# A change to a kernel

A Trainium2 kernel in raw Bass. Each change is traced through the code before it is run; then its result is given, and at the end why.

## The inputs

From the reference program:

~~~python
kernel_name = 'mk_gnn_preln_d1_gnn_r32_9c816e'
~~~

The reference program's inputs, by name, type and shape:

~~~text
x: float32 [3125, 128]
src: int32 [103125]
dst: int32 [103125]
edge_attr_16: float32 [103125, 16]
L0_gnn_W1: float32 [5, 256, 256]
L0_gnn_B1: float32 [5, 256]
L0_gnn_BNW: float32 [5, 256]
L0_gnn_BNB: float32 [5, 256]
L0_gnn_W2: float32 [5, 128, 256]
L0_gnn_B2: float32 [5, 128]
L0_gnn_EW: float32 [5, 128, 16]
L0_gnn_EB: float32 [5, 128]
~~~

## The kernel

This version passes the check below. Parts that the changes do not touch are left out, as marked.

~~~python
import concourse.bass as bass
from concourse import mybir
from contextlib import ExitStack
P = 128
N_NODES, D = 3125, 128
N_EDGES, EDGE_F = 103125, 16
HID = 2 * D
LAYERS = 5
EPS = 1e-5
NODE_TILES = -(-N_NODES // P)
LAST_ROWS = N_NODES - (NODE_TILES - 1) * P
REC = 1 + EDGE_F
GW = 3
SG = 6
SC = SG * GW
COLS = 25 * 7 * SC
STRIPS = COLS // SC
GROUPS = COLS // GW
CHUNKS = 7
CW = COLS // CHUNKS
CSTRIPS = CW // SC
WIN_G = P
WIN = 2 * P
STEP = 8
AW = NODE_TILES * GW
AP = AW + 1
SLOTS = 2
DST_SLOTS = 2
CNT_BANKS = 3
FIRSTS = -(-N_EDGES // WIN) - 1
LIN = (FIRSTS + 1) * WIN
PAIRS = LIN + WIN
FAR = 1 << 20
STRIPS0, GB = 10, 126
BLOCK0 = STRIPS0 * SG
BLOCKS = 1 + -(-(GROUPS - BLOCK0) // GB)
KEYG = BLOCK0 + (BLOCKS - 1) * GB
CHUNK_GROUPS = GROUPS // CHUNKS
OV = 2
KEYS = KEYG + OV * CHUNKS
ROW_TILES = 33
RUN = 11
TILES = ROW_TILES * NODE_TILES
STEPS = -(-(-(-N_EDGES // P)) // RUN)
DW = 40
# ... lines 46 to 51 stand in the diff
PAD_TILES = TILES + NODE_TILES
BATCHES = PAD_TILES // BATCH
UNITS = -(-NODE_TILES // 4)
UW = 4 * P
TERMS = 6
SK = TERMS * REC
PIECES = 2
UPPER = 64
LW = 504
# ... lines 61 to 65 left out
FIRST_UNITS = 4
# ... lines 67 to 71 left out
F32, BF16, FP16, I32 = mybir.dt.float32, mybir.dt.bfloat16, mybir.dt.float16, mybir.dt.int32
AX = mybir.AxisListType
W1A, W2T, B1, BNW, BNB, B2 = 0, 256, 512, 514, 516, 518
# ... lines 75 to 86 stand in the diff
SPARE_ROWS, LO_AT = 6, 2250
AGG0_AT, AGG0_SPAN = 68, 106
class Steps:
    def __init__(self, engine, sem, base=0):
        self.engine, self.sem, self.base, self.n = engine, sem, base, 0
    def then(self, ins):
        self.n += 1
        ins.then_inc(self.sem, 1)
        self.engine.wait_ge(self.sem, self.base + self.n)
def in_block(b):
    return BLOCK0 if b == 0 else GB
# ... lines 98 to 116 left out
def overflow_at(c):
    return OV_AT[c] + sum(at < OV_AT[c] for at in OV_AT)
def window_of(i, q):
# ... lines 120 to 125 stand in the diff
    return HALVES.index((c, h))
def ln_tiles(u, at):
    return range(2 * (u - at), min(2 * (u - at) + 2, NODE_TILES)) if at <= u else ()
# ... lines 129 to 135 stand in the diff
        def sem(name):
            return whole.enter_context(nc.semaphore(name))
        def sb(ctx, name, shape, dt):
            return ctx.enter_context(nc.sbuf_tensor(name, shape, dt))
        banks = [whole.enter_context(nc.psum_tensor(f"bank{i}", [P, 512], F32)) for i in range(8)]
        adj_t = sb(whole, "adj", [P, NODE_TILES * COLS], BF16)
# ... lines 142 to 145 left out
        agg0 = h1[:, 1, :]
        s6 = sb(whole, "edge_sums", [SK, COLS], BF16)
        cst = sb(whole, "const_rows", [P, C_COLS], F32)
        wp = sb(whole, "weights", [P, WP_COLS], F32)
        mp = h1[:, 0, COLS - MP_COLS:COLS]
        ident_pad = sb(whole, "ident", [P, 2 * SC + P], BF16)
        ident = ident_pad[:, SC:SC + P]
# ... lines 153 to 214 left out
        with ExitStack() as ctx:
# ... lines 216 to 228 left out
            ones = sb(ctx, "ones", [P, 1], F32)
# ... lines 230 to 246 left out
            lo_oh = [carve(PAIR * SG * P), h1[:, 1, LO_AT:LO_AT + PAIR * SG * P // 2].bitcast(BF16)]
            a_oh = [carve(PAIR * SG * AP) for _ in range(SLOTS)]
# ... lines 249 to 255 stand in the diff
            piece = agg0[0:SK, at:at + CW // 2].bitcast(BF16)
            at += CW // 2
            iota_d = agg0[:, at:at + DW]
            assert at + DW <= 4 * CW and LO_AT >= 5 * CW
            at = LO_AT + PAIR * SG * P // 2
            ov_st = agg0[:, at:at + OV * AW // 2].bitcast(BF16)
            assert at + OV * AW // 2 <= COLS
            words = adj_t[:, :].bitcast(I32).rearrange("p (k w) -> p k w", k=NODE_TILES)
# ... lines 264 to 285 left out
            def a_st(b):
                return adj[0:in_block(b), 2 * b + 1, STAGE + 5 * WIN_G:STAGE + 6 * WIN_G]
            def less_st(b):
                return wordsf[0:in_block(b), 2 * b + 1, s0:s0 + FIRSTS]
            def within_st(b):
                return wordsf[0:in_block(b), 2 * b + 1, s0 + WIN_G:s0 + WIN_G + WIN]
            first_i = words[:, 2 * BLOCKS, s0:s0 + FIRSTS]
# ... lines 293 to 298 stand in the diff
            tab = wordsf[:, :, TAB_AT // 2:TAB_AT // 2 + ROW_TILES]
            x_st = wordsf[:, :, X_AT // 2:X_AT // 2 + D]
            attr_i = wordsf[:, :, ATTR_AT // 2:ATTR_AT // 2 + ROW_TILES * REC]
# ... lines 302 to 309 left out
            s_lidx = sem("row_indices_made")
# ... lines 311 to 329 left out
            s_attr = [sem(f"attr_rows{m}_loaded") for m in range(len(ATTR_PARTS))]
            s_x = sem("x_loaded")
            s_zero = sem("x_pad_zeroed")
            s_diag_m = sem("piece_matrices_made")
            s_oh = sem("onehots_made")
# ... lines 335 to 340 stand in the diff
            s_stk = sem("stack_written")
            s_pc = sem("stack_piece_out")
# ... lines 343 to 358 left out
            cnt_ps, att_ps, stack_ps, agg0_ps = banks[0:CNT_BANKS], banks[3:5], banks[5], banks[6:8]
# ... lines 360 to 363 left out
            def equal(out, values, key, n, j):
                pairs = values[:, 0:n].rearrange("p (c t) -> p c t", t=2)
                return nc.vector.tensor_tensor(out.rearrange("p (j c t) -> p j c t", j=j, t=2),
                                               pairs.unsqueeze(1).to_broadcast([P, j, n // 2, 2]),
                                               key.unsqueeze(2).to_broadcast([P, j, n // 2, 2]), ALU.is_equal)
            def agg0_products(k, c, bank, stop):
                for s in pieces_of(k):
                    last = nc.tensor.matmul(bank[:, 0:CW], hp[:, k, s, :], adj[:, k, ds(c * CW, CW)],
# ... lines 372 to 378 stand in the diff
                                        skip_group_check=True)
            def stacked_out(out, w):
                return nc.scalar.activation(out, stack_ps[0:SK, 0:w], ACT.Identity, bias=cst[0:SK, PLUS1:PLUS1 + 1])
            with nc.Block() as block:
                @block.sync
                def _(sp):
                    sp.dma_start(first_i, first.partition_broadcast(P)).then_inc(s_first, 16)
                    at = 0
                    for h in range(2):
                        n = DST_ROWS[h] * ROW_TILES
                        sp.dma_start(dst_st(h), dst_win[:, at:at + n]).then_inc(s_dst, 16)
                        at += n
                    def attr_rows(m):
                        a, b = ATTR_PARTS[m]
                        sp.dma_start(attr_i[:, a:b, :],
                                     attr[:, a * ROW_TILES * REC:b * ROW_TILES * REC].rearrange(
# ... lines 395 to 400 stand in the diff
                    attr_rows(2)
                    sp.wait_ge(s_zero, 1)
# ... lines 403 to 408 left out
                    sp.dma_start(wp[:, :], wpack[0]).then_inc(l_wp, 16)
                    sp.dma_start(mp, mpack[0]).then_inc(l_mp, 16)
                    sp.wait_ge(s_start, BLOCKS)
# ... lines 412 to 435 left out
                def _(pool):
# ... lines 437 to 497 left out
                    for u in range(STRIPS):
                        if u == PICK_AT:
                            pool.wait_ge(s_step, 3 * SPARE_ROWS)
# ... lines 501 to 508 left out
                    pool.wait_ge(s_ov, OV * CHUNKS)
                @block.vector
                def _(dve):
# ... lines 512 to 517 stand in the diff
                        V.tensor_tensor(dst_oh[:, i % DST_SLOTS, :].rearrange("p (q w) -> p q w", q=RUN),
                                        iota_d.unsqueeze(1).to_broadcast([P, RUN, DW]),
                                        rel_d[:, k, t:t + RUN].unsqueeze(2).to_broadcast([P, RUN, DW]),
                                        ALU.is_equal).then_inc(s_doh, 1)
# ... lines 522 to 524 left out
                    def row_indices(a, b):
                        n = in_block(a)
                        V.tensor_copy(row_i[0:n, a:b], count1[0:n, a:b]).then_inc(s_lidx, 1)
# ... lines 528 to 603 left out
                    for u in range(STRIPS):
                        for c in range(CHUNKS):
                            if u == OV_AT[c]:
                                dve.wait_ge(s_kout, 2 * (BLOCKS + 1))
                                one_hots(overflow_batch(c), KEYG + c * OV, OV)
                        if u % PAIR == 0:
                            strips = min(PAIR, STRIPS - u)
                            dve.wait_ge(s_kout, 2 * (block_of(u + strips - 1) + 1))
                            one_hots(batch_at(u), SG * u, strips * SG)
                        if u + LEAD < STEPS:
                            dst_one_hots(u + LEAD)
                        if u == 0:
                            dve.wait_ge(l_c, 16)
                            dve.wait_ge(s_ident, 1)
# ... lines 618 to 623 stand in the diff
                            if u == keys_strip(b):
                                keys(b)
# ... lines 626 to 629 left out
                        if u == SHIFT_AT:
# ... lines 631 to 633 left out
                            V.tensor_tensor(ln_shift, ln_minus, ln_rstd, ALU.mult).then_inc(s_sh, 1)
# ... lines 635 to 659 left out
                    V.tensor_scalar(w1, w1, 1.0 / LN_SCALE, None, ALU.mult).then_inc(w1_scaled, 1)
# ... lines 661 to 668 left out
                def _(pe):
                    def transpose_keys(bank, at, st, n):
                        return nc.tensor.matmul(bank[:, at:at + n], st, ident[0:n, 0:n], start=(at == 0), stop=True,
# ... lines 672 to 680 stand in the diff
                        else:
                            for n, st in enumerate((ov_lo, ov_a)):
                                for i in range(OV):
                                    last = transpose_keys(bank, n * GB + i * CHUNKS, st[:, i * WIN_G:(i + 1) * WIN_G], CHUNKS)
                        last.then_inc(s_tr, 1)
                    def counts(n, batch, first, tiles, own=None):
# ... lines 687 to 691 left out
                        for g in range(tiles):
                            last = nc.tensor.matmul(cnt_ps[n % CNT_BANKS][:, g * AW:(g + 1) * AW], lo[:, g * P:(g + 1) * P],
                                                    a[:, g * AP:g * AP + AW], start=(g == 0), stop=True,
                                                    skip_group_check=True)
                        if own is not None:
                            to = cnt_ps[n % CNT_BANKS][:, 0:SG * AW].rearrange("p (g k m) -> p g k m", g=SG, m=GW)
                            for k in range(own * SC // P, min((own * SC + SC - 1) // P, NODE_TILES - 1) + 1):
                                at = SC + own * SC - k * P
                                last = nc.tensor.matmul(to[:, :, k, :], ident, ident_pad[:, at:at + SC], start=False, stop=True,
# ... lines 701 to 707 stand in the diff
                                pe.wait_ge(s_attr[m], 16)
                        for q in range(RUN):
                            t = (i % 3) * RUN + q
                            c0 = window_of(i, q)
                            for c in range(CHUNKS):
# ... lines 713 to 731 stand in the diff
                    for n in range(WARM_START):
                        nc.tensor.matmul(agg0_ps[1][:, 0:P], iota_lo[:, :], iota_lo[:, :], start=True, stop=True)
                    for i in range(LEAD):
                        attr_step(i)
                    transposes(0)
                    for u in range(STRIPS):
# ... lines 738 to 740 left out
                        for b in range(1, BLOCKS):
                            if u == keys_strip(b) + 1:
                                transposes(b)
                        if u == OV_KEYS_AT + 1:
                            transposes(BLOCKS)
# ... lines 746 to 751 stand in the diff
                                if c >= 1:
                                    pe.wait_ge(s_s6, c)
                                stack(CW).then_inc(s_stk, 1)
                            if u == step_strip(last_step(c)) + 4:
                                pe.wait_ge(s_diag_m, 1)
                                pe.wait_ge(s_pc, 2 * c + 1)
                                take_off(diag_a, CW).then_inc(s_stk, 1)
                            if u == step_strip(last_step(c)) + 6:
                                pe.wait_ge(s_pc, 2 * c + 2)
                                take_off(diag_b, CW).then_inc(s_stk, 1)
# ... lines 762 to 783 left out
                    for k in range(NODE_TILES):
# ... lines 785 to 788 left out
                        last = agg0_products(k, c, agg0_ps[c % 2], k == NODE_TILES - 1)
                    last.then_inc(s_agg0, 1)
                    for n in range(WARM_TAIL):
                        nc.tensor.matmul(att_ps[1][:, 0:CW], adj[:, 0, 0:P], adj[:, 0, 0:CW], start=True, stop=True)
                @block.scalar
                def _(act):
                    def keys_out(b):
# ... lines 796 to 810 stand in the diff
                    def high_piece(i):
                        act.wait_ge(s_y, min(4 * i + 4, NODE_TILES))
                        nc.scalar.activation(units(hp, i)[:, :, 0, :], units(x_st, i), ACT.Copy).then_inc(s_hi, 1)
                    def chunk_out(c):
# ... lines 815 to 817 left out
                        nc.scalar.activation(agg0[:, c * CW:(c + 1) * CW], agg0_ps[c % 2][:, 0:CW],
                                             ACT.Copy).then_inc(s_agg0_ev, 1)
                    keys_out(0)
                    for u in range(STRIPS):
                        for c in range(CHUNKS):
                            if u == OV_AT[c]:
                                n = overflow_at(c)
                                act.wait_ge(s_cnt, n + 1)
                                if c >= 1:
                                    act.wait_ge(s_ov, OV * c)
                                nc.scalar.activation(ov_st, cnt_ps[n % CNT_BANKS][:, 0:OV * AW],
                                                     ACT.Copy).then_inc(s_ev, 1)
# ... lines 830 to 835 stand in the diff
                        if u == OV_KEYS_AT + 1:
                            keys_out(BLOCKS)
                        for c in range(CHUNKS):
                            at = u - step_strip(last_step(c))
                            if at == 1:
# ... lines 841 to 847 stand in the diff
                                act.wait_ge(s_stk, 3 * c + 1)
                                stacked_out(piece, CW).then_inc(s_pc, 1)
                            if at == 5:
                                act.wait_ge(s_stk, 3 * c + 2)
                                stacked_out(piece, CW).then_inc(s_pc, 1)
                            if at == 7:
                                act.wait_ge(s_stk, 3 * c + 3)
                                stacked_out(s6[:, c * CW:(c + 1) * CW], CW).then_inc(s_s6, 1)
                        for k in ln_tiles(u, SUMS_AT):
                            if k == 0:
                                act.wait_ge(s_x, 32)
                            nc.scalar.activation(x_st[:, k, :], x_st[:, k, :], ACT.Copy, accum_out=ln_sum[:, k:k + 1]
                                                 ).then_inc(s_sum, 1)
                            if k == NODE_TILES - 1:
                                act.wait_ge(s_sum, NODE_TILES)
                                nc.scalar.activation(ln_minus, ln_sum, ACT.Copy, scale=-1.0 / D).then_inc(s_minus, 1)
# ... lines 864 to 869 stand in the diff
                                act.wait_ge(s_mv, NODE_TILES)
                                nc.scalar.activation(ln_sd, ln_sq, ACT.Sqrt, bias=cst[:, EPSC:EPSC + 1], scale=1.0 / D
# ... lines 872 to 919 left out
            with nc.If(general > 0):
                with nc.Block() as block:
# ... lines 922 to 991 left out
                    def _(pe):
                        def batch(u, t):
                            pe.wait_ge(s_goh, u * BATCHES + t + 1)
                            for g in range(SG):
                                for j in range(BATCH):
                                    n = g * BATCH + j
                                    nc.tensor.matmul(cnt_ps[0][:, g * AW:(g + 1) * AW], g_lo[:, j * P:(j + 1) * P],
                                                     g_a[:, n * AP:n * AP + AW], start=False, stop=True,
                                                     skip_group_check=True)
                            for j in range(BATCH):
                                last = nc.tensor.matmul(att_ps[0][0:REC, 0:SC], g_attr[:, j * REC:(j + 1) * REC],
                                                        g_dst[:, j * SC:(j + 1) * SC], start=False, stop=True,
                                                        skip_group_check=True)
                            last.then_inc(s_gcnt, 1)
                        pe.wait_ge(s_gset, 1)
                        with pe.Fori(0, STRIPS) as u:
                            nc.tensor.matmul(cnt_ps[0][:, 0:SG * AW], g_zero[:, 0:P], g_zero[:, 0:SG * AW], start=True, stop=True,
                                             skip_group_check=True)
                            nc.tensor.matmul(att_ps[0][:, 0:SC], g_zero[:, 0:P], g_zero[:, 0:SC], start=True, stop=True,
                                             skip_group_check=True)
# ... lines 1012 to 1018 stand in the diff
                            take_off(diag_b, SC).then_inc(s_gstack, 1)
# ... lines 1020 to 1023 left out
                        with pe.Fori(0, CHUNKS) as c:
                            nc.tensor.matmul(agg0_ps[0][:, 0:CW], g_zero[:, 0:P], g_zero[:, 0:CW], start=True, stop=True,
                                             skip_group_check=True)
                            def both(k, moving):
                                for s in pieces_of(0):
                                    last = nc.tensor.matmul(agg0_ps[0][:, 0:CW], hp[:, ds(k, 1), s, :].rearrange("p a f -> p (a f)"), moving,
# ... lines 1030 to 1034 left out
                            with pe.Fori(0, NODE_TILES - 1) as k:
                                both(k, adj[:, ds(k, 1), ds(c * CW, CW)].rearrange("p a c -> p (a c)"))
                                pe.wait_ge(s_gload, (c * NODE_TILES + k + 1) * 16)
                                both(k, rest_view(0, CW)).then_inc(s_gfree, 1)
                            single(adj[:, NODE_TILES - 1, ds(c * CW, CW)])
                            pe.wait_ge(s_gload, (c + 1) * (NODE_TILES * 16))
                            single(rest_view(0, CW)).then_inc(s_gfree, 1)
# ... lines 1042 to 1044 left out
                    @block.scalar
                    def _(act):
# ... lines 1047 to 1053 stand in the diff
                            stacked_out(piece[:, 0:SC], SC).then_inc(s_gpc, 1)
                            act.wait_ge(s_gstack, 3 * u + 3)
                            stacked_out(s6[:, ds(u * SC, SC)], SC).then_inc(s_gs6, 1)
                        with act.Fori(0, CHUNKS) as c:
                            act.wait_ge(s_gagg, c + 1)
                            nc.scalar.activation(agg0[:, ds(c * CW, CW)], agg0_ps[0][:, 0:CW], ACT.Copy).then_inc(s_gagg_ev, 1)
        with ExitStack() as ctx:
            tail = sb(ctx, "last_unit", [P, 2 * D], F32)
            uw = sb(ctx, "bound_parts", [P, HID], F32)
            mt = uw[0:SK, :]
            row = sb(ctx, "bound_row", [P, 4, D], F32)
            ones = sb(ctx, "ones2", [P, P], F32)
            stats = sb(ctx, "bn_stats", [P, 2, CHUNKS * 6], F32)
# ... lines 1067 to 1074 stand in the diff
            w1_ps = [banks[4:6], banks[6:8]]
            def w1_bank(c, h):
# ... lines 1077 to 1094 left out
            bn_ready = sem("bn_ready")
            relu_done = sem("relu_done")
            w2_done = sem("w2_done")
            t_done = sem("bias_added")
# ... lines 1099 to 1105 stand in the diff
                ((3, 0), (6, 0)),
                ((4, 0), (8, 0)),
# ... lines 1108 to 1131 left out
            with nc.Block() as block:
# ... lines 1133 to 1261 left out
                def _(act):
# ... lines 1263 to 1274 left out
                    def deviation(l, h):
                        act.wait_ge(mv_done, 2 * l + h + 1)
                        nc.scalar.activation(sd[:, h:h + 1], mv[:, h, 1:2], ACT.Sqrt, bias=cst[:, EPSC:EPSC + 1]).then_inc(sd_done, 1)
                    def relu(h, a, b):
                        v = h1[:, h, a:b]
                        nc.scalar.activation(v, v, ACT.Relu, bias=shift[:, h, 0:1], scale=scale[:, h:h + 1]).then_inc(relu_done, 1)
                    def relu_bank(c, h):
                        nc.scalar.activation(h1[:, h, columns(c)], w1_bank(c, h), ACT.Relu, bias=shift[:, h, 1:2],
                                             scale=scale[:, h:h + 1]).then_inc(relu_done, 1)
                    def high_piece(l, u):
                        act.wait_ge(t_done, l * UNITS + u + 1)
# ... lines 1286 to 1297 stand in the diff
                        relu_bank(4, 1)
                        if not final:
# ... lines 1300 to 1326 left out
                def _(dve):
                    V = nc.vector
                    def weights(l, final):
# ... lines 1330 to 1332 left out
                        V.tensor_scalar(w1, w1, inv[:, 0:1], None, ALU.mult).then_inc(w1_scaled, 1)
# ... lines 1334 to 1342 left out
                    def bn(l, h, steps):
                        one = slice(h, h + 1)
# ... lines 1345 to 1358 stand in the diff
                        V.tensor_scalar(v, v, 0.0, None, ALU.max).then_inc(dve_relu_done, 1)
# ... lines 1360 to 1370 stand in the diff
                        assert steps.n == BN_STEPS
                    def add_bias(l, u):
                        k, r = tiles_of(u), rows_of(u)
                        dve.wait_ge(w2_done, l * UNITS + u + 1)
                        V.tensor_tensor(unit_view(0, u), w2_view(u),
                                        wp[0:r, B2:B2 + D].unsqueeze(1).to_broadcast([r, k, D]), ALU.add).then_inc(t_done, 1)
                    def low_piece(l, u):
                        dve.wait_ge(hi_done, l * UNITS + u + 1)
                        low = hp_view(u, 1) if u < UNITS - 1 else half_of(1).unsqueeze(1)
                        V.scalar_tensor_tensor(low, unit_view(0, u), 0.0, hp_view(u, 0), ALU.max,
                                               ALU.subtract).then_inc(hp_done, 1)
# ... lines 1382 to 1413 left out
def kernel(x, src, dst, edge_attr_16, L0_gnn_W1, L0_gnn_B1, L0_gnn_BNW, L0_gnn_BNB, L0_gnn_W2, L0_gnn_B2,
# ... lines 1415 to 1427 left out
    attr = by_tile(rec, 0).reshape(P, PAD_TILES * REC)
# ... lines 1429 to 1432 left out
    dst_lin = np.ascontiguousarray(pair[:LIN, 1])
    far = np.full(ORDER * P + 1, FAR, np.int32)
    far[:N_EDGES] = np.asarray(dst)
    order = np.stack([far[p * ORDER:(p + 1) * ORDER + 1] for p in range(P)])
    tiles = np.array([window_of(t // RUN, t % RUN) + DW // 2 for t in range(TILES)], np.int32).repeat(P)
    tiles[:N_EDGES] = np.asarray(dst)
    dst_win = np.ascontiguousarray(tiles.reshape(TILES, P).T)
    first = np.ascontiguousarray(dst_lin[WIN::WIN].reshape(1, FIRSTS))
    w1, w2 = np.asarray(L0_gnn_W1), np.asarray(L0_gnn_W2)
    ew, eb = np.asarray(L0_gnn_EW), np.asarray(L0_gnn_EB)
    wpack = np.zeros((LAYERS, P, WP_COLS), np.float32)
    wpack[:, :, W1A:W1A + HID] = w1[:, :, :D].transpose(0, 2, 1)
    wpack[:, :, W2T:W2T + HID] = w2.transpose(0, 2, 1).reshape(LAYERS, 2, P, D).transpose(0, 2, 1, 3).reshape(LAYERS, P, HID)
    for at, v in ((B1, L0_gnn_B1), (BNW, L0_gnn_BNW), (BNB, L0_gnn_BNB)):
        wpack[:, :, at:at + 2] = np.asarray(v).reshape(LAYERS, 2, P).transpose(0, 2, 1)
    wpack[:, :, B2:B2 + D] = np.asarray(L0_gnn_B2)[:, None, :]
    mpack = np.zeros((LAYERS, P, MP_COLS), np.float32)
# ... lines 1450 to 1453 left out
    consts = np.zeros((P, C_COLS), np.float32)
    for t, (s_piece, m_piece) in enumerate(((0, 0), (0, 1), (0, 2), (1, 0), (1, 1), (2, 0))):
        rows = slice(t * REC, (t + 1) * REC)
        consts[t * REC, PLUS1] = 1.0
        consts[rows, S_A] = -1.0 if s_piece >= 1 else 0.0
# ... lines 1459 to 1471 stand in the diff
    out = nc.dram_tensor("out", (N_NODES, D), F32, kind="ExternalOutput").ap()
# ... lines 1473 to 1478 stand in the diff
~~~

## The check

Each version is built for the chip and then run in the instruction-level simulator with its race detector on. The run must end, and the outputs must be finite and agree with the reference within bounds. A version can fail by a data race, a semaphore race, a deadlock, NaN or inf, wrong values, a read of memory that it has not written, or a refusal by the build. The simulator fills memory that was never written with NaN and refuses most reads of bytes that still belong to an earlier tile. The race detector takes semaphore waits and drains, with what follows from them, as order. Queue order serves between TensorE's matmuls and transposes, except in the row-tile case below; on another engine it does not order a compute instruction's write after an earlier compute instruction's read, whatever the distance. It also counts as data races, when nothing orders them, two engines on one PSUM bank and 32-partition quadrant, reads included; two matmuls from different row tiles of one tiling mode into one bank and quadrant; and two Pool instructions in which different Q7 cores both read or both write the same 16 partitions, the cores being counted from each operand's start partition. A wait on an engine's compute instruction covers its earlier compute instructions. Most reads of SBUF or PSUM bytes last written under another tensor's name are refused, padding included.

## Change 1, to the kernel above

~~~diff
--- before.py
+++ after.py
@@ -46,6 +46,9 @@
 LEAD = 6
 ATTR_PARTS = ((0, 2), (2, 4), (4, 9), (9, 16), (16, 25))
 DST_ROWS = (13, 12)
+ACT_FIRST, ACT_STEPS, ACT_RUN = 18, 28, 4
+ACT_ROWS, MIDDLE = 2 * RUN + 1, DW // 2
+ACT_PARTS = RUN * ACT_STEPS // ACT_RUN
 ORDER = -(-N_EDGES // P)
 SELF_TILE = TILES
 BATCH = 5
@@ -75,12 +78,15 @@
 WP_COLS = 646
 W1B, EWB = 0, 256
 MP_COLS = 256 + SK
-PLUS1, S_A, S_B, M_A, M_B, EPSC, ZERO, STACK = 0, 1, 2, 3, 4, 5, 6, 8
+PLUS1, S_A, S_B, M_A, M_B, EPSC, ZERO, ACT_BASE, STACK = 0, 1, 2, 3, 4, 5, 6, 7, 7 + ACT_RUN
+GROUP_COLS = 32
+COL_GROUPS = P // GROUP_COLS
 C_COLS = STACK + SK
 ds = bass.ds
 STAGE, DST_AT, TAB_AT, X_AT, ATTR_AT = 616, 1640, 1706, 1772, 2028
 SUMS_AT, SQUARES_AT, SHIFT_AT, NORM_AT = 7, 20, 34, 36
 BOUNDS_TILE = 14
+KEYS_OUT_AT, KEYS_IN_AT = 3, 6
 PICK_AT, OV_KEYS_AT, CHECK_AT = 32, 45, 74
 PAIR = 2
 OV_AT = (56, 60, 74, 98, 124, 148, 170)
@@ -120,6 +126,11 @@
     return P * (i // 3) + 43 * (i % 3) + 4 * q - 17
 def last_step(c):
     return max(i for i in range(STEPS) if window_of(i, 0) < (c + 1) * CW)
+def act_index(i):
+    s, odd = divmod(i - ACT_FIRST, 2)
+    return s if not odd and 0 <= s < ACT_STEPS else None
+def vector_steps(i):
+    return sum(act_index(j) is None for j in range(i))
 def step_strip(i):
     return max(i - LEAD, 0)
 def half_at(c, h):
@@ -129,7 +140,8 @@
 def agg0_steps(u):
     n = CHUNKS * NODE_TILES - NODE_TILES
     return [(j // NODE_TILES, j % NODE_TILES) for j in range(n) if AGG0_AT + j * AGG0_SPAN // n == u]
-def gin_program(nc, x, first, dst_lin, pair_lin, order, dst_win, src, dst, attr, consts, wpack, mpack, out, rest_dram, starts, picks):
+def gin_program(nc, x, first, dst_lin, pair_lin, order, dst_win, src, dst, attr, consts, wpack, mpack, dst_act, pattern, ones_row, out,
+                rest_dram, starts, picks, keys_dram):
     assert COLS % CHUNKS == 0 and CW % SC == 0 and CHUNKS % 2 == 1 and UNITS % 2 == 1
     assert SG * AW <= 512 and PAD_TILES % BATCH == 0 and TILES * P >= N_EDGES and STEPS * RUN <= TILES
     with ExitStack() as whole:
@@ -249,7 +261,7 @@
             key_lo = carve(KEYS * 2).rearrange("p (g t) -> p g t", t=2)
             uw0, row0 = lo_oh[0][:, 0:2 * HID].bitcast(F32), lo_oh[0][:, 2 * HID:2 * HID + 8 * D].bitcast(F32).rearrange("p (n f) -> p n f", n=4)
             ab0, ub0 = a_oh[0][:, 0:8].bitcast(F32), a_oh[0][:, 8:12].bitcast(F32)
-            sums = agg0[0:REC, 0:CW]
+            sums = agg0[:, 0:CW]
             at = CW
             dst_oh = agg0[:, at:at + DST_SLOTS * RUN * DW].rearrange("p (b x) -> p b x", b=DST_SLOTS)
             at += DST_SLOTS * RUN * DW
@@ -293,6 +305,20 @@
             assert 2 * BLOCKS + 3 <= 21 and max(FIRSTS, 2 * WIN_G + WIN) <= 512 and STAGE + 1024 <= DST_AT
             def dst_st(h):
                 return words[:, 2 * BLOCKS + 1 + h, s0:s0 + DST_ROWS[h] * ROW_TILES]
+            half = adj_t[:, :].bitcast(FP16).rearrange("p (k c) -> p k c", k=NODE_TILES)
+            win_dst = words[0:ACT_PARTS, 21, s0:s0 + ACT_RUN * P]
+            win_key = half[0:ACT_PARTS, 22, STAGE:STAGE + ACT_RUN * P]
+            win_square = half[0:ACT_PARTS, 22, STAGE + ACT_RUN * P:STAGE + 2 * ACT_RUN * P]
+            windows = half[0:ACT_ROWS, 2 * BLOCKS, STAGE + 1024 - RUN * DW:STAGE + 1024]
+            LONG, SHORT, SHORT_AT = 8, 3, STAGE + 1024 - 3 * P
+            def key_row(s):
+                if s < 2 * LONG:
+                    return half[0:ACT_ROWS, 2 * BLOCKS + 1 + s // LONG, STAGE + s % LONG * P:STAGE + (s % LONG + 1) * P]
+                r, at = divmod(s - 2 * LONG, SHORT)
+                return half[0:ACT_ROWS, r, SHORT_AT + at * P:SHORT_AT + (at + 1) * P]
+            long_rows = half[:, 2 * BLOCKS + 1:2 * BLOCKS + 3, STAGE:STAGE + LONG * P]
+            short_rows = half[:, 0:(ACT_STEPS - 2 * LONG) // SHORT, SHORT_AT:SHORT_AT + SHORT * P]
+            assert ACT_PARTS <= P and (ACT_STEPS - 2 * LONG) % SHORT == 0 and (ACT_STEPS - 2 * LONG) // SHORT <= 4
             def squares(k):
                 return adj[:, 21 + k // 8, STAGE + k % 8 * D:STAGE + (k % 8 + 1) * D]
             rel_d = wordsf[:, :, DST_AT // 2:DST_AT // 2 + ROW_TILES]
@@ -335,6 +361,12 @@
             s_cnt = sem("tiles_counted")
             s_ev = sem("counts_evacuated")
             s_doh = sem("dst_onehots_made")
+            s_win = sem("act_windows_loaded")
+            s_keys = sem("act_keys_made")
+            s_kst = sem("act_keys_stored")
+            s_kld = [sem(f"act_keys{n}_loaded") for n in range(2)]
+            s_dist = sem("distances_made")
+            s_aoh = sem("act_onehots_made")
             s_step = sem("attr_step_summed")
             s_att = sem("attr_chunk_summed")
             s_sums = sem("attr_chunk_out")
@@ -372,7 +404,10 @@
                                             start=(k == 0 and s == 0), stop=stop and s == pieces_of(k)[-1])
                 return last
             def stack(w):
-                return nc.tensor.matmul(stack_ps[0:SK, 0:w], cst[0:REC, STACK:STACK + SK], sums[:, 0:w],
+                return nc.tensor.matmul(stack_ps[0:SK, 0:w], cst[:, STACK:STACK + SK], sums[:, 0:w],
+                                        start=True, stop=True, skip_group_check=True)
+            def stack_general(w):
+                return nc.tensor.matmul(stack_ps[0:SK, 0:w], cst[0:REC, STACK:STACK + SK], sums[0:REC, 0:w],
                                         start=True, stop=True, skip_group_check=True)
             def take_off(diag, w):
                 return nc.tensor.matmul(stack_ps[0:SK, 0:w], diag[:, :], piece[:, 0:w], start=False, stop=True,
@@ -395,6 +430,7 @@
                                          "p (k x) -> p k x", k=b - a)).then_inc(s_attr[m], 16)
                     attr_rows(0)
                     sp.dma_start(cst[:, :], consts).then_inc(l_c, 16)
+                    sp.dma_start(win_dst, dst_act).then_inc(s_win, 16)
                     sp.wait_ge(s_row[0], 16)
                     attr_rows(1)
                     sp.wait_ge(s_pair[0], 16)
@@ -512,6 +548,8 @@
                     V = nc.vector
                     steps = Steps(dve, s_chain)
                     def dst_one_hots(i):
+                        if act_index(i) is not None:
+                            return
                         if i >= DST_SLOTS:
                             dve.wait_ge(s_step, i - DST_SLOTS + 1)
                         k, t = i // 3, (i % 3) * RUN
@@ -618,6 +656,13 @@
                             V.tensor_scalar(diag_a[:, :], ident[0:SK, 0:SK], cst[0:SK, S_A:S_A + 1], None, ALU.mult)
                             V.tensor_scalar(diag_b[:, :], ident[0:SK, 0:SK], cst[0:SK, S_B:S_B + 1], None,
                                             ALU.mult).then_inc(s_diag_m, 1)
+                        if u == 1:
+                            dve.wait_ge(s_win, 16)
+                            for j in range(ACT_RUN):
+                                last = V.tensor_scalar(win_key[:, j * P:(j + 1) * P], win_dst[:, j * P:(j + 1) * P],
+                                                       cst[0:ACT_PARTS, ACT_BASE + j:ACT_BASE + j + 1], None, ALU.subtract)
+                            steps.then(last)
+                            V.tensor_tensor(win_square, win_key, win_key, ALU.mult).then_inc(s_keys, 1)
                         for b in range(1, BLOCKS):
                             if u == starts_strip(b):
                                 block_starts(b)
@@ -672,9 +717,9 @@
                                                 skip_group_check=True)
                     def transposes(b):
                         pe.wait_ge(s_key, 2 * b + 2)
-                        if b >= 2:
-                            pe.wait_ge(s_kout, 2 * b - 2)
-                        bank = agg0_ps[b % 2]
+                        if b >= 1:
+                            pe.wait_ge(s_kout, 2 * b)
+                        bank = agg0_ps[0]
                         if b < BLOCKS:
                             transpose_keys(bank, 0, lo_st(b), in_block(b))
                             last = transpose_keys(bank, GB, a_st(b), in_block(b))
@@ -701,7 +746,10 @@
                                                         skip_group_check=True)
                         last.then_inc(s_cnt, 1)
                     def attr_step(i):
-                        pe.wait_ge(s_doh, i + 1)
+                        if act_index(i) is None:
+                            pe.wait_ge(s_doh, vector_steps(i) + 1)
+                        else:
+                            pe.wait_ge(s_aoh, act_index(i) + 1)
                         k = i // 3
                         for m, (a, _) in enumerate(ATTR_PARTS):
                             if i == 3 * a:
@@ -713,19 +761,30 @@
                                 a, b = max(c0, c * CW), min(c0 + DW, (c + 1) * CW)
                                 if a >= b:
                                     continue
-                                opens = c not in begun
-                                if opens:
+                                g = (i * RUN + q) % COL_GROUPS
+                                if c not in begun:
                                     begun.add(c)
                                     if c >= 2:
                                         pe.wait_ge(s_sums, c - 1)
-                                last = nc.tensor.matmul(att_ps[c % 2][0:REC, a - c * CW:b - c * CW],
+                                    nc.tensor.matmul(att_ps[c % 2][:, 0:CW], ident, ident_pad[:, 0:1].to_broadcast([P, CW]),
+                                                     start=True, stop=True, skip_group_check=True)
+                                last = nc.tensor.matmul(att_ps[c % 2][g * GROUP_COLS:g * GROUP_COLS + REC, a - c * CW:b - c * CW],
                                                         attr_i[:, k, t * REC:(t + 1) * REC],
                                                         dst_oh[:, i % DST_SLOTS, q * DW + a - c0:q * DW + b - c0],
-                                                        start=opens, stop=True, skip_group_check=True)
+                                                        start=False, stop=True, skip_group_check=True)
                         last.then_inc(s_step, 1)
                         for c in range(CHUNKS):
                             if i == last_step(c):
                                 pe.sem_inc(s_att, 1)
+                    def distances(s):
+                        if s == 0:
+                            pe.wait_ge(s_kld[0], 64)
+                        if s == 2 * LONG:
+                            pe.wait_ge(s_kld[1], 48)
+                        if s >= 1:
+                            pe.wait_ge(s_aoh, s)
+                        nc.tensor.matmul(agg0_ps[1][:, 0:RUN * DW], key_row(s), windows, start=True, stop=True,
+                                         skip_group_check=True).then_inc(s_dist, 1)
                     begun = set()
                     pe.wait_ge(s_ident, 1)
                     pe.wait_ge(s_iota, 1)
@@ -746,6 +805,8 @@
                         counts(strip_at(u), batch_at(u), u % PAIR * SG, SG, u)
                         if u + LEAD < STEPS:
                             attr_step(u + LEAD)
+                        if act_index(u + LEAD + 1) is not None:
+                            distances(act_index(u + LEAD + 1))
                         for c in range(CHUNKS):
                             if u == step_strip(last_step(c)) + 2:
                                 pe.wait_ge(s_sums, c + 1)
@@ -796,15 +857,25 @@
                         act.wait_ge(s_tr, b + 1)
                         for n, out in enumerate((key_lo, key_a)):
                             if b < BLOCKS:
-                                src_ps = agg0_ps[b % 2][:, n * GB:n * GB + in_block(b)]
+                                src_ps = agg0_ps[0][:, n * GB:n * GB + in_block(b)]
                                 nc.scalar.activation(out[:, base_of(b):base_of(b) + in_block(b)],
                                                      src_ps.unsqueeze(2).to_broadcast([P, in_block(b), 2]),
                                                      ACT.Copy).then_inc(s_kout, 1)
                             else:
-                                src_ps = agg0_ps[b % 2][:, n * GB:n * GB + OV * CHUNKS].rearrange("p (i c) -> p c i", i=OV)
+                                src_ps = agg0_ps[0][:, n * GB:n * GB + OV * CHUNKS].rearrange("p (i c) -> p c i", i=OV)
                                 nc.scalar.activation(out[:, KEYG:KEYG + OV * CHUNKS].rearrange("p (c i) t -> p c i t", i=OV),
                                                      src_ps.unsqueeze(3).to_broadcast([P, CHUNKS, OV, 2]),
                                                      ACT.Copy).then_inc(s_kout, 1)
+                    def act_one_hots(i):
+                        act.wait_ge(s_dist, act_index(i) + 1)
+                        act.wait_ge(s_step, i - DST_SLOTS + 1)
+                        nc.scalar.activation(dst_oh[:, i % DST_SLOTS, :], agg0_ps[1][:, 0:RUN * DW], ACT.Relu).then_inc(s_aoh, 1)
+                    def load_keys(n, rows, a, b, k):
+                        for m in range(2):
+                            act.dma_start(rows[m * RUN:(m + 1) * RUN], keys_dram[m][:, a * P:b * P].rearrange("q (k x) -> q k x", k=k)
+                                          ).then_inc(s_kld[n], 16)
+                        act.dma_start(rows[2 * RUN:ACT_ROWS], ones_row[:, a * P:b * P].rearrange("q (k x) -> q k x", k=k)
+                                      ).then_inc(s_kld[n], 16)
                     def normalise(k):
                         nc.scalar.activation(x_st[:, k, :], x_st[:, k, :], ACT.Relu, bias=ln_shift[:, k:k + 1],
                                              scale=ln_rstd[:, k:k + 1]).then_inc(s_y, 1)
@@ -830,6 +901,19 @@
                         n = strip_at(u)
                         act.wait_ge(s_cnt, n + 1)
                         nc.scalar.activation(out_view(u), bank_view(n % CNT_BANKS), ACT.Copy).then_inc(s_ev, 1)
+                        if act_index(u + LEAD + 1) is not None:
+                            act_one_hots(u + LEAD + 1)
+                        if u == KEYS_OUT_AT:
+                            act.wait_ge(s_keys, 1)
+                            act.wait_ge(s_lidx, 3)
+                            for m, part in enumerate((win_key, win_square)):
+                                act.dma_start(keys_dram[m].rearrange("q (a x) -> (q a) x", x=ACT_RUN * P), part).then_inc(s_kst, 16)
+                            act.dma_start(windows, pattern).then_inc(s_kld[0], 16)
+                        if u == KEYS_IN_AT:
+                            act.wait_ge(s_kst, 32)
+                            load_keys(0, long_rows, 0, 2 * LONG, 2)
+                            act.wait_ge(s_key, 4)
+                            load_keys(1, short_rows, 2 * LONG, ACT_STEPS, (ACT_STEPS - 2 * LONG) // SHORT)
                         for b in range(1, BLOCKS):
                             if u == keys_strip(b) + 1:
                                 keys_out(b)
@@ -841,7 +925,7 @@
                                 act.wait_ge(s_att, c + 1)
                                 if c >= 1:
                                     act.wait_ge(s_stk, 3 * c - 2)
-                                nc.scalar.activation(sums, att_ps[c % 2][0:REC, 0:CW], ACT.Copy).then_inc(s_sums, 1)
+                                nc.scalar.activation(sums, att_ps[c % 2][:, 0:CW], ACT.Copy).then_inc(s_sums, 1)
                             if at == 3:
                                 if c == 0:
                                     act.wait_ge(l_c, 16)
@@ -864,6 +948,7 @@
                         for k in ln_tiles(u, SQUARES_AT):
                             if k == 0:
                                 act.wait_ge(s_minus, 1)
+                                act.wait_ge(s_kst, 32)
                             nc.scalar.activation(squares(k), x_st[:, k, :], ACT.Square, bias=ln_minus[:, k:k + 1],
                                                  accum_out=ln_sq[:, k:k + 1]).then_inc(s_mv, 1)
                             if k == NODE_TILES - 1:
@@ -1012,7 +1097,7 @@
                             with pe.Fori(0, BATCHES) as t:
                                 batch(u, t)
                             pe.wait_ge(s_gev, u + 1)
-                            stack(SC).then_inc(s_gstack, 1)
+                            stack_general(SC).then_inc(s_gstack, 1)
                             pe.wait_ge(s_gpc, 2 * u + 1)
                             take_off(diag_a, SC).then_inc(s_gstack, 1)
                             pe.wait_ge(s_gpc, 2 * u + 2)
@@ -1047,7 +1132,7 @@
                         with act.Fori(0, STRIPS) as u:
                             act.wait_ge(s_gcnt, (u + 1) * BATCHES)
                             nc.scalar.activation(out_view(u), bank_view(0), ACT.Copy)
-                            nc.scalar.activation(sums[:, 0:SC], att_ps[0][0:REC, 0:SC], ACT.Copy).then_inc(s_gev, 1)
+                            nc.scalar.activation(sums[0:REC, 0:SC], att_ps[0][0:REC, 0:SC], ACT.Copy).then_inc(s_gev, 1)
                             act.wait_ge(s_gstack, 3 * u + 1)
                             stacked_out(piece[:, 0:SC], SC).then_inc(s_gpc, 1)
                             act.wait_ge(s_gstack, 3 * u + 2)
@@ -1067,8 +1152,8 @@
             small = sb(ctx, "bn_small", [P, 28], F32)
             mv = small[:, 0:4].rearrange("p (h s) -> p h s", h=2)
             ab = small[:, 4:8]
-            sd, rstd, scale, ub = (small[:, a:a + 2] for a in range(8, 16, 2))
-            means, ms, shift = (small[:, a:a + 4].rearrange("p (h s) -> p h s", h=2) for a in range(16, 28, 4))
+            sd, rstd, scale, ub, minus_w = (small[:, a:a + 2] for a in range(8, 18, 2))
+            minus, shift = (small[:, a:a + 4].rearrange("p (h s) -> p h s", h=2) for a in range(20, 28, 4))
             x_res = hp_t[:, 0:2 * NODE_TILES * D].bitcast(F32).rearrange("p (k f) -> p k f", k=NODE_TILES)
             agg_ps, edge_ps, bound_ps = (banks[3], banks[0]), banks[1], banks[2]
             w2_ps = banks[0:FIRST_UNITS]
@@ -1099,7 +1184,7 @@
             hi_done = sem("high_piece_done")
             o_done = sem("out_added")
             o_st = sem("out_stored")
-            BN_STEPS = 8
+            BN_STEPS = 7
             RELU_WAITS = (
                 ((1, 0), (5, 0)),
                 ((2, 0), (0, 1)),
@@ -1286,12 +1371,12 @@
                         nc.scalar.activation(hp_view(u, 0), unit_view(0, u), ACT.Relu).then_inc(hi_done, 1)
                     def normalise(l, final):
                         deviation(l, 0)
-                        act.wait_ge(bn_ready, 2 * l + 1)
+                        act.wait_ge(bn_ready, 4 * l + 2)
                         for u in range(3):
                             relu(0, u * UW, (u + 1) * UW)
                         deviation(l, 1)
                         relu(0, 3 * UW, 4 * UW)
-                        act.wait_ge(bn_ready, 2 * l + 2)
+                        act.wait_ge(bn_ready, 4 * l + 4)
                         relu(1, 0, UW)
                         relu(1, 2 * UW, 3 * UW)
                         relu(1, 3 * UW, LATE * LW)
@@ -1345,14 +1430,15 @@
                         dve.wait_ge(st_done, l * len(HALVES) + half_at(CHUNKS - 1, h) + 1)
                         V.bn_aggr(mv[:, h, :], stats[:, h, :]).then_inc(mv_done, 1)
                         dve.wait_ge(mv_done, 2 * l + h + 1)
-                        V.tensor_tensor(means[:, h, 0:1], mv[:, h, 0:1], wp[:, B1 + h:B1 + h + 1], ALU.add)
-                        V.tensor_copy(means[:, h, 1:2], mv[:, h, 0:1])
+                        V.scalar_tensor_tensor(minus[:, h, 0:1], mv[:, h, 0:1], wp[:, B1 + h:B1 + h + 1], minus_w[:, one], ALU.add,
+                                               ALU.mult)
+                        steps.then(V.tensor_tensor(minus[:, h, 1:2], mv[:, h, 0:1], minus_w[:, one], ALU.mult))
                         dve.wait_ge(sd_done, 2 * l + h + 1)
                         steps.then(V.reciprocal(rstd[:, one], sd[:, one]))
-                        steps.then(V.tensor_tensor(scale[:, one], rstd[:, one], wp[:, BNW + h:BNW + h + 1], ALU.mult))
-                        steps.then(V.tensor_tensor(ms[:, h, :], means[:, h, :], scale[:, one].to_broadcast([P, 2]), ALU.mult))
-                        V.tensor_tensor(shift[:, h, :], wp[:, BNB + h:BNB + h + 1].to_broadcast([P, 2]), ms[:, h, :],
-                                        ALU.subtract).then_inc(bn_ready, 1)
+                        V.tensor_tensor(scale[:, one], rstd[:, one], wp[:, BNW + h:BNW + h + 1], ALU.mult).then_inc(bn_ready, 1)
+                        V.scalar_tensor_tensor(shift[:, h, :], minus[:, h, :], rstd[:, one],
+                                               wp[:, BNB + h:BNB + h + 1].to_broadcast([P, 2]), ALU.mult,
+                                               ALU.add).then_inc(bn_ready, 1)
                     def relu(l, h, a, b, steps):
                         v = h1[:, h, a:b]
                         steps.then(V.tensor_scalar(v, v, scale[:, h:h + 1], shift[:, h, 0:1], ALU.mult, ALU.add))
@@ -1360,11 +1446,12 @@
                     def normalise(l):
                         steps = Steps(dve, bn_c, l * BN_STEPS)
                         dve.wait_ge(l_c, 16)
+                        steps.then(V.tensor_scalar(minus_w, wp[:, BNW:BNW + 2], -1.0, None, ALU.mult))
                         for h in range(2):
                             for c in range(LATE, CHUNKS):
                                 statistics(l, c, h)
                             bn(l, h, steps)
-                        dve.wait_ge(bn_ready, 2 * l + 2)
+                        dve.wait_ge(bn_ready, 4 * l + 4)
                         dve.wait_ge(h1_ev, (l + 1) * EVICTED)
                         relu(l, 1, UW, 2 * UW, steps)
                         relu(l, 0, 4 * UW, (LATE + 1) * LW, steps)
@@ -1459,13 +1546,27 @@
         consts[rows, S_B] = -1.0 if s_piece >= 2 else 0.0
         consts[rows, M_A] = -1.0 if m_piece >= 1 else 0.0
         consts[rows, M_B] = -1.0 if m_piece >= 2 else 0.0
-        consts[0:REC, STACK + t * REC:STACK + (t + 1) * REC] = np.eye(REC)
+        for g in range(COL_GROUPS):
+            consts[g * GROUP_COLS:g * GROUP_COLS + REC, STACK + t * REC:STACK + (t + 1) * REC] = np.eye(REC)
     consts[:, EPSC] = EPS
+    act_steps = [ACT_FIRST + 2 * n for n in range(ACT_STEPS)]
+    own_dst = tiles.reshape(TILES, P)
+    dst_act = np.stack([np.concatenate([own_dst[i * RUN + q] for i in act_steps[a * ACT_RUN:(a + 1) * ACT_RUN]])
+                        for q in range(RUN) for a in range(ACT_STEPS // ACT_RUN)])
+    for q in range(RUN):
+        for n, i in enumerate(act_steps):
+            consts[q * (ACT_STEPS // ACT_RUN) + n // ACT_RUN, ACT_BASE + n % ACT_RUN] = window_of(i, q) + MIDDLE
+    column = np.arange(DW) - MIDDLE
+    pattern = np.zeros((ACT_ROWS, RUN, DW), np.float16)
+    for q in range(RUN):
+        pattern[q, q], pattern[RUN + q, q] = 2 * column, -1.0
+    pattern[2 * RUN] = 1 - column * column
     arrays = {
         "x": np.ascontiguousarray(x), "first": first, "dst_lin": dst_lin, "pair": pair, "order": order,
         "dst_win": dst_win,
         "src": by_tile(src, 0, np.arange(N_NODES)),
         "dst": by_tile(dst, -1, np.arange(N_NODES)), "attr": attr, "consts": consts, "wpack": wpack, "mpack": mpack,
+        "dst_act": dst_act, "pattern": pattern.reshape(ACT_ROWS, RUN * DW), "ones_row": np.ones((1, ACT_STEPS * P), np.float16),
     }
     nc = bacc.Bacc("TRN2", target_bir_lowering=False, num_devices=1)
     ins = [nc.dram_tensor(n, a.shape, mybir.dt.from_np(a.dtype), kind="ExternalInput").ap() for n, a in arrays.items()]
@@ -1473,6 +1574,7 @@
     def scratch(name, shape, dt):
         return nc.dram_tensor(name, shape, dt, kind="Internal").ap()
     gin_program(nc, *ins, out, scratch("rest_dram", (P, NODE_TILES * COLS), BF16),
-                scratch("starts", (KEYG,), I32), scratch("picks", (OV * CHUNKS,), I32))
+                scratch("starts", (KEYG,), I32), scratch("picks", (OV * CHUNKS,), I32),
+                scratch("keys_dram", (2, RUN, ACT_STEPS * P), FP16))
     r = run_bass_kernel_spmd(nc, [arrays], core_ids=[0])
     return r.results[0]["out"]
~~~

### Trace

1. Hunks in order.
- Constants: 28 ACT steps, `ACT_ROWS` = 23, `ACT_PARTS` = 11*28/4 = 77. `STACK` moves from 8 to 11, with `ACT_BASE` at 7..10.
- `act_index`, `vector_steps` and new arguments.
- `sums` grows to 128 partitions.
- Staging views in `adj_t`, and seven semaphores.
- `stack` contracts 128 rows; `stack_general` contracts 17.
- SP loads `win_dst`. DVE skips the ACT steps and builds `win_key` and `win_square` at u == 1.
- `transposes` and `keys_out` use bank 6 only.
- `attr_step` zeroes the bank, then accumulates in four column groups. `distances` writes bank 7.
- ACT gets Relu one-hots, key stores and key loads.
- Batch norm: `minus_w`, `minus`, `bn_ready` counted by 4, `BN_STEPS` 7.
- Host arrays and `keys_dram`.

2. Step numbering. `STEPS` = ceil(806/11) = 74. ACT steps are 18, 20, ..., 72. For i=18 the index is 0; for 72 it is 27; 73 is odd. DVE makes 0..17 and the odd ones. `attr_step(19)` waits `s_doh` for `vector_steps(19)+1` = 19, and step 19 is the 19th vector step. The counts agree.

3. One-hot slots. ACT step i writes slot 0. Its wait `s_step >= i-1` means `attr_step(i-2)`, the last reader of slot 0, is complete. PE reads it after `s_aoh >= act_index(i)+1`. DVE's step 19 uses slot 1 and waits `s_step >= 18`, so step 17 has been read. These waits close both directions.

4. Is there a cycle? At u=11 PE runs `counts`, `attr_step(17)`, then `distances(0)`; ACT waits `s_cnt`, then `s_dist >= 1` and `s_step >= 17`. PE strip 12 takes `attr_step(18)` with `s_aoh >= 1`. At u=13 `distances(1)` waits `s_aoh >= 1`, from u=11. At u=65 index 27 needs `s_aoh >= 27`, from u=63. Every wait looks backwards or to an instruction already issued.

5. Bank 7. `distances` writes 440 fp32, 1760 bytes. ACT's read is covered by `s_aoh` before the next write. `agg0_products` reaches c=1 only at u = 68+25*106//150 = 85, after `attr_step(72)` at u=66 has waited `s_aoh >= 28`. `WARM_START` is on PE itself.

6. Bank 6. `transposes(b)` waits `s_kout >= 2b`, so all reads by `keys_out(b-1)` are done. After the overflow block, PE first writes bank 6 again at u=68. DVE's overflow one-hots at u=56 wait `s_kout >= 20`, and PE consumes those. Two blocks sharing one `keys_strip` would now stall, since `keys_out(b-1)` follows that strip's counts; the definition is left out.

7. Key arithmetic. The matmul gives 2*d*col - d*d + 1 - col*col = 1 - (d-col)^2. Relu gives 1 on equality and 0 otherwise. Columns lie in -20..19, so constants reach -399, exact in fp16, as are in-window d and d*d. Operands are `[23,128]` and `[23,440]`, both fp16 from partition 0. DRAM row q*7+a, element (n%4)*128 matches the host's `ACT_BASE` rows, and the reload splits 3584 into 2*1024 and 4*384. `s_kld[0]` gets 16+48 = 64 and `s_kld[1]` gets 48, the waited totals.

8. Lifetime of staged rows. Strip u evacuates columns 18u..18u+17 of every block. `windows` occupies 1200..1639 of block 18, first hit by strip 66 (1188..1205); its last reader is `distances(27)` at u=65, on which ACT waits before strip 66. Long key s=8 starts at 616, hit at strip 34 and read at 27; later ones have more room. Short rows start at 1256, strip 69. ACT waits on every distance, so none is overwritten early.

9. What lay there before? `first_i` covers 402 words, columns 616..1419 of block 18, overlapping `windows`. ACT waits `s_lidx >= 3` before loading the pattern; whether three increments cover every use is in left-out lines. Long rows overwrite `dst_st` in blocks 19 and 20. The printed order is `s_keys` through `s_kst`, which covers earlier DVE reads; the reader of `dst_st` is not printed.

10. Short rows in block 3, columns 1256..1639, cover `a_st(1)` at 1256..1383. ACT waits `s_key >= 4`, which orders DVE's writes but not PE's `transposes(1)` read. Does anything else? ACT at u=6 has already waited on strip 6's `s_cnt`; if `keys_strip(1) + 1 <= 6`, the transposes precede those counts on PE and the wait covers them. If it is later, the DMA write races the read. `keys_strip` is left out, and block 1 is needed by strip 10, so this stays the main doubt.

11. Squares. Blocks 21..24 are rewritten from u=20, after `s_kst >= 32`. `win_dst` was consumed before `s_keys`. Closed.

12. Attribute sums. The opening matmul multiplies by column 0 of `ident_pad`, in the padding before the identity, so it writes zeros and sets the bits over all 128 partitions and 450 columns. Later matmuls use `start=False` at partitions 0, 32, 64, 96 with 17 rows. The Trainium skill's PSUM page says different column tiles may access one bank; every one contracts 128 rows, so no row tiles differ. The eye blocks in `consts` at 32g add the four groups. ACT's full read finds only written data.

13. Semaphore order on DVE. The four subtractions end in `steps.then(last)`, which covers the earlier three before the square. `cst` was waited on at u=0.

14. Batch norm. `shift` = BNB - (mean+B1)*w*rstd, the old value. Steps: 1 + 2*2 + 2 relus = 7. `bn_ready` rises by 2 per half, 4 per layer, matching 4l+2 and 4l+4. Rewriting `minus_w` next layer follows its readers through `steps.then`; `minus` and `rstd` follow through DVE's `bn_ready` wait. `small` uses columns up to 27 of 28.

15. Host order `dst_act, pattern, ones_row` matches the parameters, and `keys_dram` comes last. `cst` grows 12 bytes per partition.

16. Weighing. No printed line fails. The riskiest access is the short-row DMA over `a_st(1)`, closed by the strip-6 `s_cnt` wait if block 1's keys are transposed by then; next is the load over `dst_st`. A pass is the likelier forecast, a data race the alternative.

Verdict before the run: it passes the check (chance of passing: 64 in 100).

### Result

The version passed the check.

## Why change 1 passed

A near version failed with a semaphore race:

~~~text
SemaphoreRace: PE (I-1526) waits for semaphore $164 act_keys_loaded >= 64, which can be met by Activation (I-4321) (incremented it to 16), Activation (I-4334) (incremented it to 32), Activation (I-4335) (incremented it to 48), Activation (I-4336) (incremented it to 64) and also by Activation (I-4336) (incremented it to 64), Activation (I-4338) (incremented it to 80), Activation (I-4339) (incremented it to 96), Activation (I-4340) (incremented it to 112): on hardware the wait may pass after either.
~~~

From that version to this one:

~~~diff
--- before.py
+++ after.py
@@ -365,5 +365,5 @@
             s_keys = sem("act_keys_made")
             s_kst = sem("act_keys_stored")
-            s_kld = sem("act_keys_loaded")
+            s_kld = [sem(f"act_keys{n}_loaded") for n in range(2)]
             s_dist = sem("distances_made")
             s_aoh = sem("act_onehots_made")
@@ -779,7 +779,7 @@
                     def distances(s):
                         if s == 0:
-                            pe.wait_ge(s_kld, 64)
+                            pe.wait_ge(s_kld[0], 64)
                         if s == 2 * LONG:
-                            pe.wait_ge(s_kld, 112)
+                            pe.wait_ge(s_kld[1], 48)
                         if s >= 1:
                             pe.wait_ge(s_aoh, s)
@@ -871,10 +871,10 @@
                         act.wait_ge(s_step, i - DST_SLOTS + 1)
                         nc.scalar.activation(dst_oh[:, i % DST_SLOTS, :], agg0_ps[1][:, 0:RUN * DW], ACT.Relu).then_inc(s_aoh, 1)
-                    def load_keys(rows, a, b, k):
+                    def load_keys(n, rows, a, b, k):
                         for m in range(2):
                             act.dma_start(rows[m * RUN:(m + 1) * RUN], keys_dram[m][:, a * P:b * P].rearrange("q (k x) -> q k x", k=k)
-                                          ).then_inc(s_kld, 16)
+                                          ).then_inc(s_kld[n], 16)
                         act.dma_start(rows[2 * RUN:ACT_ROWS], ones_row[:, a * P:b * P].rearrange("q (k x) -> q k x", k=k)
-                                      ).then_inc(s_kld, 16)
+                                      ).then_inc(s_kld[n], 16)
                     def normalise(k):
                         nc.scalar.activation(x_st[:, k, :], x_st[:, k, :], ACT.Relu, bias=ln_shift[:, k:k + 1],
@@ -909,10 +909,10 @@
                             for m, part in enumerate((win_key, win_square)):
                                 act.dma_start(keys_dram[m].rearrange("q (a x) -> (q a) x", x=ACT_RUN * P), part).then_inc(s_kst, 16)
-                            act.dma_start(windows, pattern).then_inc(s_kld, 16)
+                            act.dma_start(windows, pattern).then_inc(s_kld[0], 16)
                         if u == KEYS_IN_AT:
                             act.wait_ge(s_kst, 32)
-                            load_keys(long_rows, 0, 2 * LONG, 2)
+                            load_keys(0, long_rows, 0, 2 * LONG, 2)
                             act.wait_ge(s_key, 4)
-                            load_keys(short_rows, 2 * LONG, ACT_STEPS, (ACT_STEPS - 2 * LONG) // SHORT)
+                            load_keys(1, short_rows, 2 * LONG, ACT_STEPS, (ACT_STEPS - 2 * LONG) // SHORT)
                         for b in range(1, BLOCKS):
                             if u == keys_strip(b) + 1:
~~~

The place that breaks most easily is the key loads that `distances` waits for. Seven ACT-queue DMAs signal it: the pattern (16), three for `long_rows` (48, so 64) and three for `short_rows` (48, so 112). In the near version all seven raised one `s_kld`. Its message names the pair: PE's wait for `>= 64` can be met with I-4336 bringing the value to 64, or with I-4336, I-4338, I-4339 and I-4340 among the increments up to 112. Nothing makes the short loads start after the long ones have landed: the `act.wait_ge(s_key, 4)` between them waits on key semaphores, not on those DMAs.

The deciding rule is in the message, and the Trainium skill's DMA page agrees: increments come from engines that finish independently, and when DMAs in flight share a semaphore a later one can fill an earlier one's count. PE could then read a `key_row` or `windows` not yet loaded.

Here `s_kld = [sem(f"act_keys{n}_loaded") for n in range(2)]` splits them. `pe.wait_ge(s_kld[0], 64)` asks for the whole total of four DMAs, and `pe.wait_ge(s_kld[1], 48)` for the whole total of three. No other increment reaches either semaphore, so sharing inside a group is harmless. Behaviour on a chip: not run.

The trace in hindsight. The forecast was right. Step 7 decided it: `s_kld[0]` gets 16+48 = 64 and `s_kld[1]` gets 48, exactly the waited totals, though it did not say why the two loads need separate semaphores. Steps 6, 9 and 10 rested on left-out lines: `keys_strip`, the uses of `first_i` and the reader of `dst_st`; step 8 also took `out_view` unseen. The pass settles, for the simulator, that no stall or race was met at those places. It does not show which strip `keys_strip(1)` is.

To carry over. When loads for two later waits are issued on one queue, check that each wait asks for the full total of its own semaphore; a wait at a partial total of a shared one can be met by the later loads' increments, unless these are ordered after the wait or after the increments that it counts.
